# A change to a kernel

A Trainium2 kernel in raw Bass. Each change is traced through the code before it is run; then its result is given, and at the end why.

## The inputs

From the reference program:

~~~python
kernel_name = 'mk_recurrent_d1_jaxref_r2_12dc44'
~~~

The reference program's inputs, by name, type and shape:

~~~text
L0_attn_x: float32 [4, 1024, 1024]
L0_attn_qkv_w: float32 [3072, 1024]
L0_attn_qkv_norm_w: float32 [1024]
L0_attn_proj_w: float32 [1024, 1024]
L0_attn_proj_norm_w: float32 [1024]
L0_attn_norm_w: float32 [1024]
L0_attn_s: float32 [16]
L0_ffn_weight: float32 [1024, 1024]
L0_ffn_bias: float32 [1024]
~~~

## The kernel

This version passes the check below. Parts that the changes do not touch are left out, as marked.

~~~python
from contextlib import ExitStack
import concourse.bass as bass
from concourse import mybir
ALU = mybir.AluOpType
ACT = mybir.ActivationFunctionType
AX_X = mybir.AxisListType.X
F32 = mybir.dt.float32
F32R = mybir.dt.float32r
F16 = mybir.dt.float16
F8 = mybir.dt.float8e4
P = 128
BANK = 512
T = 128
CHUNKS = 2
BT = CHUNKS * T
# ... lines 16 to 27 left out
def program(nc, x, qkv_w, proj_w, decay, ffn_w, ffn_b, norm_cols, x_turned, out):
    batch, seq, C = x.shape
    H = decay.shape[0]
    D = C // H
    NCB = C // P
    HALF = C // BANK
    CPH = NCB // HALF
    NB = batch * seq // BT
    NCHUNK = seq // T
    assert 2 * D == P and T == P and C == HALF * BANK and seq % BT == 0 and HALF == CHUNKS == 2
# ... lines 38 to 40 left out
    with ExitStack() as ctx:
# ... lines 42 to 45 left out
        def sem(name):
            return ctx.enter_context(nc.semaphore(name))
# ... lines 48 to 52 left out
        xt = sb("xt", [P, 4, C])
# ... lines 54 to 60 left out
        v_sum = sb("v_sum", [P, 2, CPH, BANK], F8)
        gate_even = sb("gate_even", [P, CHUNKS, C])
# ... lines 63 to 80 left out
        y_odd = sb("y_odd", [P, C])
        norm_rows = sb("norm_rows", [P, T, CHUNKS, 2])
        sum_hi = sb("sum_hi", [P, 3, CPH, T], F16)
        sum_lo = sb("sum_lo", [P, 3, CPH, T], F16)
        ffn_sum = sb("ffn_sum", [P, 3, CPH, BANK], F8)
        v_sum_last = sb("v_sum_last", [P, CPH, BANK], F8)
        SUMS = 3 * CPH * T + 4 * CPH * BANK // 4
# ... lines 88 to 94 stand in the diff
        q_decay = arena[:, QL_OFF:QL_OFF + C].rearrange("p (r t) -> p r t", r=PR)
        k_decay = arena[:, QL_OFF + C:QL_OFF + 2 * C]
        state = arena[:, ST_OFF:SM_OFF].rearrange("p (k r e) -> p k r e", k=2, r=PR)
        scores_m = arena[:, SM_OFF:ARENA].rearrange("p (h e r t) -> p h e r t", h=HALF, e=2, r=CPH)
        b_turned = arena[:, SM_OFF:ARENA].rearrange("p (c j t) -> p c j t", c=CHUNKS, j=NCB)
        sq_sum = sb("sq_sum", [P, CHUNKS, 2, T])
        mask = sb("mask", [P, 2, PR, T])
# ... lines 102 to 122 left out
        bias_row = gate_even[0:1, 0, :]
# ... lines 124 to 131 left out
        NG = 4
        ring = ps("ring", [P, NG, BANK])
# ... lines 134 to 138 left out
        s_cols = sem("cols_loaded")
        s_bias, s_stok = sem("bias_loaded"), sem("s_tok_loaded")
        s_bias_ps, s_bias_made, s_peak_ps = sem("bias_spread_ps"), sem("bias_made"), sem("peak_ps")
        s_ident, s_iota, s_cut = sem("ident_made"), sem("iotas_made"), sem("mask_cut")
        s_state0 = sem("state_zeroed")
        s_ones, s_peak = sem("constants_set"), sem("peak_taken")
        s_cols_made, s_neg, s_tables = sem("cols_made"), sem("decay_negated"), sem("tables_made")
        s_exps = sem("exponents_made")
        s_w = [sem(f"w_loaded{i}") for i in range(RAW + 2)]
# ... lines 148 to 155 stand in the diff
            sem(n) for n in ("y_made", "y_turned", "a_hi_made", "a_lo_made", "b_full_made", "b_hi_made", "b_lo_made"))
        s_ffn, s_z, s_gate = sem("ffn_ps"), sem("z_made"), sem("gate_made")
        s_ysum, s_wsum = sem("y_summed"), sem("ffn_weights_summed")
        s_bw, s_bsum, s_bshi, s_bslo, s_vwsum = (
            sem(n) for n in ("b_weighed", "b_summed", "b_sum_hi_made", "b_sum_lo_made", "v_weights_summed"))
        s_vseed, s_vbase, s_vsum = sem("v_bank_begun"), sem("v_base_made"), sem("v_sum_made")
        s_zpart, s_zbase, s_zbias = sem("z_part_made"), sem("z_base_made"), sem("z_base_biased")
        s_qk, s_q, s_k, s_vps, s_v = sem("qk_ps"), sem("q_made"), sem("k_made"), sem("v_ps"), sem("v_made")
        s_ql, s_kt, s_kl, s_kv = sem("q_decayed"), sem("k_turned"), sem("k_decayed"), sem("kv_ps_made")
        s_sd, s_st = sem("state_decayed"), sem("state_made")
        s_sc, s_scm, s_o = sem("scores_ps"), sem("scores_masked"), sem("o_ps_made")
        s_sq, s_ohi, s_olo, s_sqw, s_red = (
            sem(n) for n in ("sq_made", "o_hi_made", "o_lo_made", "sq_weighted", "sq_summed"))
        s_sqt, s_gvar, s_gpow, s_gamma = sem("sq_total_ps"), sem("gamma_var"), sem("gamma_pow"), sem("gamma_diag")
        s_sum_cols = sem("sum_cols_made")
        s_xt = [sem(f"x_turned_loaded{c}") for c in range(CHUNKS)]
        s_norm_out, s_norm_in = sem("norm_stored"), sem("norm_rows_loaded")
        s_centred, s_yn = sem("y_centred"), sem("y_turned_made")
        s_ow, s_spread, s_os = sem("o_weighted"), sem("gamma_spread_ps"), sem("o_scaled")
        s_pr, s_m, s_add = sem("proj_ps"), sem("gated"), sem("out_added")
        s_add_last = sem("last_out_added")
# ... lines 177 to 187 stand in the diff
            return g % NCHUNK == 0
        def is_last(g):
            return g % NCHUNK == NCHUNK - 1
        def passes_on(g):
            return g - g // NCHUNK
        def takes_over(g):
            return g - (g + NCHUNK - 1) // NCHUNK
        def of_half(i, c, h):
            return chunk(i, c) * HALF + h + 1
        def of_ffn(i, c, h):
            return h * CHUNKS + c + 1 if i == 0 else of_half(i, c, h)
        PRODUCTS = ("p1", "p6", "p2", "p7", "p4", "p5", "p3")
        FACTORS = {"p1": ("a11", "w11"), "p2": ("a12", "w21"), "p3": ("S4", "w22"), "p4": ("a22", "T4"),
                   "p5": ("S1", "T1"), "p6": ("S2", "T2"), "p7": ("S3", "T3")}
        SHARED = {"p1": "p1", "p2": "p1", "p6": "p6", "p7": "p6", "p4": "p6", "p5": "p5", "p3": "p5"}
        V_PRODUCTS = ("p1", "p5", "p2", "p6", "p3", "p7", "p4")
# ... lines 204 to 213 left out
        def of_gate(i, c, h):
            return of_half(i, c, h) if i < 2 else of_z(i, c, h)
# ... lines 216 to 223 left out
        def v_at(i, c):
            if i < 2:
                return ((s_v, of_half(i, c, 1)),)
# ... lines 227 to 238 left out
        def v_weights_of(name):
# ... lines 240 to 244 left out
            return qkv_q[:, k * CPH:(k + 1) * CPH, 2 * C + n * BANK:2 * C + (n + 1) * BANK]
# ... lines 246 to 256 left out
        def weights_of(name):
# ... lines 258 to 260 left out
            return ffn_q[:, k * CPH:(k + 1) * CPH, n * BANK:(n + 1) * BANK]
# ... lines 262 to 310 left out
        for i in range(NB):
            if i > 0:
# ... lines 313 to 322 left out
                else:
                    ring_uses += [("v product", i, "p1"), ("v product", i, "p5"), ("v product", i, "p6")]
            for c in range(CHUNKS):
# ... lines 326 to 328 left out
                elif i > 1 and c == 0:
                    ring_uses += [("product", i, "p1"), ("product", i, "p6")]
                elif i > 1:
                    ring_uses.append(("product", i, "p5"))
# ... lines 333 to 341 left out
                else:
# ... lines 343 to 346 left out
                    for h in range(HALF):
                        ring_uses.append(("proj", i, 0, h))
                        if i == NB - 1:
                            ring_uses.append(("spread" if h else "total", NB - 1, 1))
        ring_uses += [("proj", NB - 1, 1, h) for h in range(HALF + 1)]
# ... lines 352 to 354 left out
        def bank_of(*use):
            if use[0] == "spread" and one_bank(*use[1:]):
                use = ("total", *use[1:])
            return ring_n[use] % NG
        def emptied(use):
# ... lines 360 to 362 left out
            if kind == "y":
                return s_alo, of_half(*use[1:])
            if kind == "b":
                return s_bf, of_half(*use[1:])
            if kind == "ffn":
                return s_z, of_ffn(*use[1:])
            if kind == "v product":
                by = {"p1": (s_v, 2 * CHUNKS * HALF + of_pair(use[1], 0)), "p5": (s_vsum, of_pair(use[1], 0)),
                      "p6": (s_v, 2 * CHUNKS * HALF + of_pair(use[1], 1))}
                return by[use[2]]
            if kind == "product":
                return s_z, of_z(use[1], *{"p1": (0, 0), "p6": (1, 0), "p5": (0, 1)}[use[2]])
            if kind == "qk":
                return (s_q, CPH * use[1] + use[2] + 1) if use[2] < CPH else (s_k, CPH * use[1] + use[2] - CPH + 1)
            if kind == "v":
                return s_v, of_half(*use[1:])
# ... lines 379 to 384 left out
            return s_m, of_half(*use[1:])
# ... lines 386 to 390 left out
        def summed_at_once(g):
            return g in (chunk(0, 0), chunk(1, 0), chunk(NB - 1, 1))
        def sums(g):
            return sum(not summed_at_once(k) for k in range(g + 1))
# ... lines 395 to 398 left out
        def o_parts(i, c):
            if (i, c) == (NB - 1, 1):
                return slice(0, CPH), slice(CPH, PR)
            return (slice(0, PR),)
        LAST_COLUMNS = (slice(0, BANK), slice(BANK, BANK + BANK // 2), slice(BANK + BANK // 2, C))
        def over_tokens(col, n):
            return col.unsqueeze(2).to_broadcast([P, col.shape[1], n])
        def tensor_program(pe):
            def free_bank(*use):
                if (by := emptied_before(*use)) is not None:
                    pe.wait_ge(*by)
                return bank_of(*use)
            def mean(which):
# ... lines 412 to 414 left out
                else:
                    to = ring[:, free_bank("mean", which), 0:1]
                pe.wait_ge(s_tot, tot_at[which])
                pe.matmul(to, mean_sq[:, :], wtot[:, which:which + 1], start=True, stop=True).then_inc(s_tot_ps, 1)
            def spread_bias():
# ... lines 420 to 422 left out
                for half in range(HALF):
                    pe.matmul(att_bank(half), mean_sq[0:1, :], bias_row[:, half * BANK:(half + 1) * BANK],
# ... lines 425 to 433 left out
            def turn_y(i, c, half, again=False):
                pe.wait_ge(s_y, turns(i, c, again) + 1)
                b = free_bank("b" if again else "y", i, c, half)
                for j in range(CPH):
                    cb = half * CPH + j
                    ins = pe.transpose(ring[:, b, j * P:(j + 1) * P], y[:, cb * P:(cb + 1) * P], ident[:, :])
                ins.then_inc(s_yt, 1)
            def ffn(i, c, half):
                ts = slice(c * T, (c + 1) * T)
                cs = slice(half * BANK, (half + 1) * BANK)
                if i == 0:
                    pe.wait_ge(s_wout, w_n["ffn", (half + 1) * CPH - 1])
                pe.wait_ge(s_alo, of_half(i, c, 1))
# ... lines 447 to 452 left out
                else:
                    to = ring[:, free_bank("ffn", i, c, half), :]
                for cb in range(NCB):
                    for part in (a_hi, a_lo):
                        ins = pe.matmul(to, part[:, cb, ts], ffn_q[:, cb, cs],
                                        start=(cb == 0 and part is a_hi), stop=(cb == NCB - 1 and part is a_lo))
                ins.then_inc(s_ffn, 1)
            def product(i, name):
                if (i, name) == (2, "p1"):
# ... lines 462 to 465 left out
                if begins:
                    b = free_bank("product", i, name)
                else:
                    b = bank_of("product", i, SHARED[name])
# ... lines 470 to 475 left out
                for j in range(CPH):
                    for k, of in enumerate(part_of(part)):
                        ins = pe.matmul(ring[:, b, :], of[:, j, :], weights_of(weights)[:, j, :],
# ... lines 479 to 481 left out
            def v_product(i, name):
                if (i, name) == (2, "p1"):
# ... lines 484 to 487 left out
                if name in ("p1", "p5"):
                    b = free_bank("v product", i, name)
                else:
                    b = bank_of("v product", i, SHARED[name])
                if name in ("p2", "p6"):
                    pe.wait_ge(s_vseed, i - 1)
                elif name == "p3":
                    pe.wait_ge(s_vbase, 2 * (i - 2) + 1)
                elif name == "p7":
                    pe.wait_ge(s_vbase, 2 * (i - 2) + 2)
                elif name == "p4":
                    pe.wait_ge(s_vsum, of_pair(i, 1))
                for j in range(CPH):
                    for k, of in enumerate(b_part_of(part)):
                        ins = pe.matmul(ring[:, b, :], of[:, j, :], v_weights_of(weights)[:, j, :],
                                        start=(name in ("p1", "p5") and j == 0 and k == 0),
                                        stop=(j == CPH - 1 and k == 1), skip_group_check=True)
                ins.then_inc(s_vps, 1)
            def project_qk(i, j):
                if j == 0:
                    pe.wait_ge(s_blo, of_half(i, 1, 1))
                b = free_bank("qk", i, j)
                for e in range(2):
# ... lines 511 to 513 left out
                    for cb in range(NCB):
                        for part in (b_hi, b_lo):
                            ins = pe.matmul(ring[:, b, e * BT:(e + 1) * BT], qkv_q[:, cb, o:o + P], part[:, cb, :],
                                            start=(cb == 0 and part is b_hi), stop=(cb == NCB - 1 and part is b_lo))
                ins.then_inc(s_qk, 1)
            def project_v(i, c, half):
                ts = slice(c * T, (c + 1) * T)
                cs = slice(half * BANK, (half + 1) * BANK)
# ... lines 522 to 524 left out
                for cb in range(NCB):
                    for part in (b_hi, b_lo):
                        ins = pe.matmul(ring[:, b, :], part[:, cb, ts],
                                        qkv_q[:, cb, 2 * C + half * BANK:2 * C + (half + 1) * BANK],
# ... lines 529 to 549 left out
            def turn_k(i, c):
                for half in range(HALF):
                    b = free_bank("k", i, c, half)
                    for j in range(CPH):
                        ins = pe.transpose(ring[:, b, j * P:(j + 1) * P], k_t[:, half * CPH + j, c * T:(c + 1) * T],
# ... lines 555 to 594 left out
            def output_scale(i, c):
                b = free_bank("total", i, c)
                if summed_at_once(chunk(i, c)):
                    pe.wait_ge(s_sq, HALF * (chunk(i, c) + 1))
                    pe.wait_ge(s_sum_cols, 2)
                    for r in range(PR):
                        ins = pe.matmul(ring[:, b, 0:2], sq[:, 0, r, :], sum_cols[:, r, :],
# ... lines 602 to 605 left out
                for kind in range(2):
                    ins = pe.matmul(ring[:, b, kind:kind + 1], sq_sum[:, c, kind, :], mean_w[:, :],
                                    start=True, stop=True)
                ins.then_inc(s_sqt, 1)
            def spread_gamma(i, c):
                pe.wait_ge(s_gamma, chunk(i, c) + 1)
                b = bank_of("spread", i, c) if one_bank(i, c) else free_bank("spread", i, c)
                pe.matmul(ring[:, b, 0:T], mean_sq[:, :], diag[:, c, :], start=True, stop=True).then_inc(s_spread, 1)
            def project_out(i, c, half):
                cs = slice(half * BANK, (half + 1) * BANK)
# ... lines 616 to 619 left out
                for cb in range(NCB):
                    if (i, c, half, cb) == (NB - 1, 0, 1, CPH):
                        spread_gamma(i, 1)
                    for k, part in enumerate(o_halves(i, c)):
                        ins = pe.matmul(ring[:, b, :], part[:, cb, :], proj_q[:, cb, cs],
                                        start=(cb == 0 and k == 0), stop=(cb == NCB - 1 and k == 1))
                ins.then_inc(s_pr, 1)
            def project_out_last():
                i, c = NB - 1, 1
                for n, cs in enumerate(LAST_COLUMNS):
                    pe.wait_ge(s_olo, chunk(i, c) + 1)
                    b = free_bank("proj", i, c, n)
                    for cb in range(NCB):
                        if n == 0 and cb == CPH:
                            pe.wait_ge(s_olo, chunk(i, c) + 2)
                        for k, part in enumerate(o_halves(i, c)):
                            ins = pe.matmul(ring[:, b, 0:cs.stop - cs.start], part[:, cb, :], proj_q[:, cb, cs],
                                            start=(cb == 0 and k == 0), stop=(cb == NCB - 1 and k == 1))
                    ins.then_inc(s_pr, 1)
            def attention(i, c):
# ... lines 640 to 644 left out
                elif i > 1 and c == 0:
                    v_product(i, "p7")
                    product(i, "p1")
                    v_product(i, "p4")
                    product(i, "p6")
                elif i > 1:
                    product(i, "p4")
                    product(i, "p5")
# ... lines 653 to 656 left out
                if i > 1 and c == 1:
                    product(i, "p3")
                more = i + 1 < NB
# ... lines 660 to 672 left out
                if c == 0:
# ... lines 674 to 676 left out
                    elif i == 1:
                        project_v(1, 1, 1)
                    else:
                        product(i, "p2")
                        product(i, "p7")
# ... lines 682 to 712 left out
            for i in range(NB):
# ... lines 714 to 725 left out
                elif i > 1:
                    v_product(i, "p1")
# ... lines 728 to 734 left out
        def vector_program(dve):
            def sum_rows(key):
# ... lines 737 to 741 left out
                dve.tensor_reduce(wsum[:, col:col + 1], of, AX_X, ALU.add,
                                  apply_absolute_value=True).then_inc(s_abs_dve, 1)
            def mean(which):
# ... lines 745 to 748 left out
                dve.tensor_reduce(wtot[:, which:which + 1], wsum[:, first:first + N_SUMS[which]], AX_X,
                                  ALU.add).then_inc(s_tot, 1)
                scale, inv = wscale[:, 2 * which:2 * which + 1], wscale[:, 2 * which + 1:2 * which + 2]
                dve.wait_ge(s_tot_ps, tot_at[which])
                total = ffn_total if which == FFN else ring[:, bank_of("mean", which), 0:1]
# ... lines 754 to 756 left out
                dve.tensor_scalar(inv, scale, FFN_EPS if which == FFN else 0.0, None, ALU.add).then_inc(s_scale, 1)
                dve.wait_ge(s_scale, at + 2)
                dve.reciprocal(inv, inv).then_inc(s_scale, 1)
            def round_weights(key):
# ... lines 761 to 765 left out
                dve.tensor_scalar(raw_tile(slot), raw_tile(slot), wscale[:, 2 * which + 1:2 * which + 2], MAGIC,
                                  ALU.mult, ALU.add).then_inc(s_round, 1)
# ... lines 768 to 808 left out
            def norm_stats(i, c):
                g = chunk(i, c)
                k = ln[:, (i % 2) * CHUNKS + c, :]
                src = x_tile(i, c)
                dve.wait_ge(s_x[x_slot(i, c)], DMA * (x_turn(i, c) + 1))
                for half in range(HALF):
                    ins = dve.bn_stats(k[:, 6 * half:6 * half + 6], src[:, half * BANK:(half + 1) * BANK])
                ins.then_inc(s_stats, 1)
                dve.wait_ge(s_stats, 2 * g + 1)
                dve.bn_aggr(k[:, 12:14], k[:, 0:12]).then_inc(s_stats, 1)
                var, a, b = k[:, 13:14], k[:, 14:15], k[:, 15:17]
                dve.wait_ge(s_stats, 2 * g + 2)
                dve.tensor_scalar(a, var, LN_EPS, None, ALU.add).then_inc(s_lnvar, 1)
                dve.wait_ge(s_lnvar, 2 * g + 1)
                dve.scalar_tensor_tensor(out=b, in0=a.to_broadcast([P, 2]), scalar=F32_EPS,
                                         in1=var.to_broadcast([P, 2]), op0=ALU.mult, op1=ALU.add).then_inc(s_lnvar, 1)
            def normalise(i, c, again=False):
# ... lines 826 to 833 left out
                dve.tensor_scalar(y[:, :], x_tile(i, c), k[:, 12:13], k[:, 13:14],
# ... lines 835 to 844 left out
            def weigh_b(i, c, half, bank):
                n = of_half(i, c, half)
# ... lines 847 to 851 left out
                dve.tensor_tensor(b_of(i, c, half), bank, over_tokens(cols[:, 0, hs], T),
                                  ALU.mult).then_inc(s_bf, 1)
            def split_a(i, c, half):
                n = of_half(i, c, half)
                hs, ts = slice(half * CPH, (half + 1) * CPH), slice(c * T, (c + 1) * T)
                bank = ring[:, bank_of("y", i, c, half), :].rearrange("p (j t) -> p j t", j=CPH)
                dve.wait_ge(s_ahi, n)
                if i == 0:
                    weigh_b(i, c, half, bank)
                dve.tensor_tensor(a_lo[:, hs, ts], bank, a_hi[:, hs, ts], ALU.subtract).then_inc(s_alo, 1)
# ... lines 862 to 867 left out
            def sum_y(i, name):
                one, other, op, split = {"S1": ("a21", "a22", ALU.add, "a22"), "S3": ("a11", "a21", ALU.subtract, "a22"),
                                         "S2": ("S1", "a11", ALU.subtract, "a11"),
                                         "S4": ("a12", "S2", ALU.subtract, "a12")}[name]
                if name == "S1":
                    dve.wait_ge(s_blo, of_half(i, 1, 1))
# ... lines 874 to 880 left out
            def sum_b(i, name):
                one, other, op = {"S1": ("a21", "a22", ALU.add), "S3": ("a11", "a21", ALU.subtract),
# ... lines 883 to 891 left out
            def add_v(i, c):
                dve.wait_ge(s_vps, of_v_product(i, "p7" if c else "p3"))
                dve.wait_ge(s_vbase, 2 * (i - 2) + (1 if c else 2))
                v = v_tok[:, c, BANK:C]
                dve.scalar_tensor_tensor(out=v, in0=ring[:, bank_of("v product", i, "p6" if c else "p5"), :],
                                         scalar=wscale[:, 7:8], in1=v, op0=ALU.mult, op1=ALU.add).then_inc(s_vsum, 1)
            def take_b(i, c, half):
                bank = ring[:, bank_of("b", i, c, half), :].rearrange("p (j t) -> p j t", j=CPH)
# ... lines 900 to 902 left out
                weigh_b(i, c, half, bank)
            def split_b(i, c, half):
                hs, ts = slice(half * CPH, (half + 1) * CPH), slice(c * T, (c + 1) * T)
                dve.wait_ge(s_bhi, of_half(i, c, half))
# ... lines 907 to 915 left out
            def ffn_bias(i, c, half):
                cs = slice(half * BANK, (half + 1) * BANK)
                dve.wait_ge(s_ffn, of_ffn(i, c, half))
                if half == 0:
                    dve.wait_ge(s_beta, chunk(i, c) + 1)
                    if i > 1:
                        dve.wait_ge(s_add, of_half(i - 2, c, 1))
                if (i, c, half) == (0, 0, 0):
                    dve.wait_ge(s_bias_made, HALF)
                if (i, c, half) == (1, 0, 0):
# ... lines 926 to 937 stand in the diff
                    scalar=ln[:, (i % 2) * CHUNKS + c, 22:23], in1=bias[:, cs] if begins else gate,
                    op0=ALU.mult, op1=ALU.add)
                ins.then_inc(s_z if n is None else s_zpart, 1)
# ... lines 941 to 947 stand in the diff
                dve.wait_ge(s_zpart, of_zpart(i, 0))
                add_product(i, 0, 1, "p6", 1)
            def take_z11(i):
                dve.wait_ge(s_ffn, of_product(i, "p2"))
                add_product(i, 0, 0, "p1")
            def go_on_z22(i):
# ... lines 954 to 981 left out
            def decay_k(i, c):
                n = passes_on(chunk(i, c))
                heads = 2 * CPH
                for half in range(HALF):
# ... lines 986 to 990 left out
                    dve.tensor_tensor(
                        k_decay[:, half * BANK:(half + 1) * BANK].rearrange("p (h d) -> p h d", d=D),
                        ring[:, bank_of("k", i, c, half), :].rearrange("p (h d) -> p h d", d=D),
                        lam_k[:, half * heads:(half + 1) * heads].unsqueeze(2).to_broadcast([P, heads, D]),
                        ALU.mult).then_inc(s_kl, 1)
            def add_state(i, c):
# ... lines 997 to 1006 left out
                for e in range(2):
                    rows, cs = slice(e * D, (e + 1) * D), slice(e * D, (e + 1) * D)
                    to = state[rows, (n + 1) % 2, :, cs]
                    if is_first(g):
                        dve.tensor_copy(to, kv_ps[rows, :, :]).then_inc(s_st, 1)
                    else:
                        dve.tensor_tensor(to, to, kv_ps[rows, :, :], ALU.add).then_inc(s_st, 1)
# ... lines 1014 to 1024 left out
            def scale_o(i, c):
# ... lines 1026 to 1028 left out
                spread = ring[:, bank_of("spread", i, c), 0:T].unsqueeze(1)
# ... lines 1030 to 1037 left out
            def output_scale(i, c):
                g = chunk(i, c)
                k = og[:, c, :]
                bank = ring[:, bank_of("total", i, c), :]
                dve.wait_ge(s_sqt, g + 1)
                dve.tensor_scalar(k[:, 0:1], bank[:, 0:1], NORM_EPS, None, ALU.add).then_inc(s_gvar, 1)
                dve.wait_ge(s_gvar, 2 * g + 1)
                dve.scalar_tensor_tensor(out=k[:, 1:2], in0=k[:, 0:1], scalar=F32_EPS, in1=bank[:, 1:2],
                                         op0=ALU.mult, op1=ALU.add).then_inc(s_gvar, 1)
            def gate_out(i, c, half):
                n = of_half(i, c, half)
                cs = slice(half * BANK, (half + 1) * BANK)
                dve.wait_ge(s_pr, n)
# ... lines 1051 to 1062 stand in the diff
                dve.scalar_tensor_tensor(out=gate, in0=ring[:, bank_of("proj", NB - 1, 1, n), 0:cs.stop - cs.start],
                                         scalar=wscale[:, 10:11], in1=gate, op0=ALU.mult, op1=ALU.mult).then_inc(s_m, 1)
                dve.wait_ge(s_m, first + n)
                dve.tensor_tensor(o, o, gate, ALU.add).then_inc(s_add_last, 1)
            def attention(i, c):
                g = chunk(i, c)
                more = i + 1 < NB
# ... lines 1070 to 1085 left out
                if c == 1:
# ... lines 1087 to 1091 left out
                    elif more:
# ... lines 1093 to 1102 left out
                if c == 0:
# ... lines 1104 to 1109 left out
                    elif i > 1:
                        take_z11(i)
                        go_on_z22(i)
                else:
# ... lines 1114 to 1117 left out
                    gate_out(i, 0, 0)
# ... lines 1119 to 1122 left out
                    gate_out(i, 0, 1)
# ... lines 1124 to 1129 left out
            norm_stats(0, 0)
            norm_stats(0, 1)
# ... lines 1132 to 1150 left out
            norm_stats(1, 0)
            ffn_bias(0, 0, 0)
            norm_stats(1, 1)
# ... lines 1154 to 1185 left out
            for key in proj_loads:
                round_weights(key)
            for i in range(NB):
                if i > 1:
                    low_part(i, "a22")
                    sum_y(i, "S1")
# ... lines 1192 to 1197 stand in the diff
                    low_part(i, "a12")
                    sum_y(i, "S4")
                if i > 0:
                    scale_o(i - 1, 1)
                if i > 1:
                    low_part(i, "S1")
                    low_part(i, "S3")
# ... lines 1205 to 1210 stand in the diff
                        sum_b(i, "S3")
                        sum_b(i, "S2")
                        sum_b(i, "S4")
                    gate_out(i - 1, 1, 0)
                    if i > 1:
                        low_b_sum(i, "S1")
                        low_b_sum(i, "S3")
# ... lines 1218 to 1229 stand in the diff
                attention(i, 1)
            for n, cs in enumerate(LAST_COLUMNS):
                gate_last(n, cs)
        def scalar_program(act):
            def sum_rows(key):
                col, n, tiles = sum_col[key], sum_act[key], tiles_of[key]
# ... lines 1236 to 1252 left out
            def take_bias():
                for half in range(HALF):
                    act.wait_ge(s_bias_ps, half + 1)
                    act.activation(bias[:, half * BANK:(half + 1) * BANK], att_bank(half), ACT.Copy,
# ... lines 1257 to 1268 left out
            def high_a(i, c, half):
                hs, ts = slice(half * CPH, (half + 1) * CPH), slice(c * T, (c + 1) * T)
                bank = ring[:, bank_of("y", i, c, half), :].rearrange("p (j t) -> p j t", j=CPH)
# ... lines 1272 to 1274 left out
                act.activation(a_hi[:, hs, ts], bank, ACT.Copy).then_inc(s_ahi, 1)
            def high_part(i, name):
# ... lines 1277 to 1285 left out
                act.activation(part_of(name)[0], y_of(name), ACT.Copy).then_inc(s_ahi, 1)
            def weigh_b(i, c):
                act.wait_ge(s_o, HALF * (chunk(i - 1, 1) + 1))
                act.wait_ge(s_yn, of_turned(i, c))
                for cb in range(NCB):
                    ins = act.activation(b_turned[:, c, cb, :], y_turned[c][:, cb, :], ACT.Copy, scale=cols[:, 0, cb:cb + 1])
                ins.then_inc(s_bw, 1)
            def high_b_sum(i, name):
# ... lines 1294 to 1296 left out
                act.activation(b_part_of(name)[0], b_of_quarter(name), ACT.Copy).then_inc(s_bshi, 1)
            def begin_v_bank(i):
                act.wait_ge(s_vps, of_v_product(i, "p1"))
                act.wait_ge(*emptied_before("v product", i, "p6"))
                act.activation(ring[:, bank_of("v product", i, "p6"), :], ring[:, bank_of("v product", i, "p1"), :],
                               ACT.Copy).then_inc(s_vseed, 1)
            def begin_v(i, c):
                act.wait_ge(s_vps, of_v_product(i, "p5" if c else "p6"))
                act.activation(v_tok[:, c, BANK:C], ring[:, bank_of("v product", i, "p5" if c else "p6"), :],
                               ACT.Copy, scale=wscale[:, 7:8]).then_inc(s_vbase, 1)
            def take_v(i, c):
                act.wait_ge(s_vps, of_v_product(i, "p4" if c else "p2"))
                act.activation(v_tok[:, c, 0:BANK], ring[:, bank_of("v product", i, "p6" if c else "p1"), :],
                               ACT.Copy, scale=wscale[:, 7:8]).then_inc(s_v, 1)
# ... lines 1311 to 1318 stand in the diff
                if i > 2:
                    act.wait_ge(s_vps, of_v_product(i - 1, "p4" if c else "p2"))
                elif i > 0:
                    act.wait_ge(s_vps, of_half(i - 1, c, 1))
                if i > 1:
                    act.wait_ge(s_yn, of_turned(i, c))
                    for cb in range(hs.start, hs.stop):
                        ins = act.activation(b_hi[:, cb, ts], y_turned[c][:, cb, :], ACT.Copy,
                                             scale=cols[:, 0, cb:cb + 1])
                    ins.then_inc(s_bhi, 1)
                    return
                act.wait_ge(s_bf, of_half(i, c, half))
                act.activation(b_hi[:, hs, ts], b_of(i, c, half), ACT.Copy).then_inc(s_bhi, 1)
            def silu(i, c, half):
# ... lines 1333 to 1339 stand in the diff
                act.wait_ge(s_qk, PR * i + j + 1)
                if i == 0 and j == 0:
                    act.wait_ge(s_scale, ALPHA)
                bank = ring[:, b, :].rearrange("p (r t) -> p r t", r=2)
                if j in (0, CPH) and i > 0:
                    act.wait_ge(s_sc, HALF * chunk(i, 0))
                if j < CPH:
# ... lines 1347 to 1349 left out
                    elif j == 0:
                        act.wait_ge(s_ql, HALF * takes_over(chunk(i, 0)))
                    act.activation(q_t[:, r:r + 2, :], bank, ACT.Copy, scale=wscale[:, 7:8]).then_inc(s_q, 1)
                else:
# ... lines 1354 to 1356 left out
                    elif j == CPH:
                        act.wait_ge(s_kt, HALF * passes_on(chunk(i, 0)))
                    act.activation(k_t[:, r:r + 2, :], bank, ACT.Copy, scale=wscale[:, 7:8]).then_inc(s_k, 1)
            def v_out(i, c, half):
                act.wait_ge(s_vps, of_half(i, c, half))
# ... lines 1362 to 1365 left out
                act.activation(v_tok[:, c, half * BANK:(half + 1) * BANK], ring[:, bank_of("v", i, c, half), :],
                               ACT.Copy, scale=wscale[:, 7:8]).then_inc(s_v, 1)
# ... lines 1368 to 1377 left out
            def high_o(i, c):
                if (i, c) == (NB - 1, 1):
                    act.wait_ge(s_vps, of_v_product(i, "p4"))
                elif c == 1:
                    act.wait_ge(s_pr, of_half(i, 0, 1))
                elif i > 0:
                    act.wait_ge(s_pr, of_half(i - 1, 1, 1))
                for n, rs in enumerate(o_parts(i, c)):
                    act.wait_ge(s_os, chunk(i, c) + n + 1)
                    act.activation(o_halves(i, c)[0][:, rs, :], ow[:, rs, :], ACT.Copy).then_inc(s_ohi, 1)
            def attention(i, c):
                more = i + 1 < NB
# ... lines 1390 to 1395 left out
                elif i > 1:
                    silu(i, 1, 0)
                    silu(i, 1, 1)
                elif i == 1:
# ... lines 1400 to 1409 left out
                if c == 1:
# ... lines 1411 to 1413 left out
                    elif i == 0:
# ... lines 1415 to 1421 left out
                if c == 0:
# ... lines 1423 to 1425 left out
                    elif i == 1:
# ... lines 1427 to 1474 left out
            for i in range(NB):
# ... lines 1476 to 1495 left out
                elif i > 1:
# ... lines 1497 to 1500 left out
                    if i + 1 < NB:
# ... lines 1502 to 1505 left out
            high_o(NB - 1, 1)
        def gpsimd_program(pool):
            def norm_scale(i, c):
                g = chunk(i, c)
                k = ln[:, (i % 2) * CHUNKS + c, :]
                if g == 0:
                    pool.wait_ge(s_ones, 4)
                pool.wait_ge(s_lnvar, 2 * g + 2)
                pool.tensor_tensor(k[:, 17:20], k[:, 14:17], halves[:, 0:3], ALU.pow).then_inc(s_rms, 1)
                pool.wait_ge(s_rms, g + 1)
                pool.tensor_scalar(k[:, 13:14], k[:, 18:19], Y_SCALE, None, ALU.mult).then_inc(s_rho, 1)
                pool.tensor_tensor(k[:, 21:22], k[:, 17:18], k[:, 19:20], ALU.mult).then_inc(s_amp, 1)
                if i > 0:
                    ffn_scale(i, c)
            def split_b(i, c, half):
                hs, ts = slice(half * CPH, (half + 1) * CPH), slice(c * T, (c + 1) * T)
                pool.wait_ge(s_bhi, of_half(i, c, half))
# ... lines 1523 to 1540 left out
            def sum_v_weights(name):
                if name == "T1":
                    pool.wait_ge(s_blo, of_half(1, 1, 1))
                else:
                    if name == "T3":
                        pool.wait_ge(s_vps, of_half(1, 1, 1))
                    pool.wait_ge(s_vwsum, ("T1", "T2", "T4", "T3").index(name))
                one, other = {"T1": ("w12", "w11"), "T2": ("w22", "T1"), "T4": ("w21", "T2"), "T3": ("w22", "w12")}[name]
# ... lines 1549 to 1555 stand in the diff
                pool.tensor_tensor(gate[:, 1, 0:BANK], gate[:, 1, 0:BANK], bias[:, 0:BANK], ALU.add).then_inc(s_zbias, 1)
            def decay_q(i, c, half):
                g = chunk(i, c)
                if is_first(g):
                    return
                n = takes_over(g)
                hs = slice(half * CPH, (half + 1) * CPH)
# ... lines 1563 to 1569 left out
            def decay_state(i, c):
                g = chunk(i, c)
                n = passes_on(g)
                if i + 1 < NB:
# ... lines 1574 to 1576 left out
                for e in range(2):
                    rows, cs = slice(e * D, (e + 1) * D), slice(e * D, (e + 1) * D)
                    pool.tensor_tensor(state[rows, (n + 1) % 2, :, cs], state[rows, n % 2, :, cs],
                                       lam_T[rows, :].unsqueeze(2).to_broadcast([D, PR, D]), ALU.mult).then_inc(s_sd, 1)
                    pool.wait_ge(s_sd, 2 * (n - g // NCHUNK - 1) + e + 1)
            def sum_squares(i, c):
# ... lines 1583 to 1591 left out
                for step, m in enumerate((PR // 2, PR // 4)):
                    pool.wait_ge(s_sqw, 3 * n + step + 1)
                    pool.tensor_tensor(sq[:, :, 0:m, :], sq[:, :, 0:m, :], sq[:, :, m:2 * m, :],
                                       ALU.add).then_inc(s_sqw, 1)
# ... lines 1596 to 1598 left out
                pool.tensor_tensor(sq_sum[:, c, :, :], sq[:, :, 0, :], sq[:, :, 1, :], ALU.add).then_inc(s_red, 1)
# ... lines 1600 to 1602 left out
                pool.wait_ge(s_gvar, 2 * g + 2)
                pool.tensor_tensor(k[:, 2:3], k[:, 1:2], halves[:, 3:4], ALU.pow).then_inc(s_gpow, 1)
                pool.wait_ge(s_gpow, g + 1)
                if g >= CHUNKS:
                    pool.wait_ge(s_spread, g - CHUNKS + 1)
                pool.tensor_scalar(diag[:, c, :], ident[:, :], k[:, 2:3], O_SCALE * C, ALU.mult, ALU.mult).then_inc(s_gamma, 1)
            def add_out(i, c, half):
# ... lines 1610 to 1616 stand in the diff
                if i == 1:
                    for name in (("T1", "T2", "T4"), ("T3",))[c]:
                        sum_v_weights(name)
                if c == 1:
                    sum_squares(i, 0)
                if not is_first(g) and not is_last(g):
                    decay_state(i, c)
# ... lines 1624 to 1628 left out
                else:
                    output_scale(i, 0)
                    if more and i > 0:
                        pool.wait_ge(s_blo, of_half(i + 1, 1, 1))
                    sum_squares(i, 1)
                    if not more:
                        output_scale(i, 1)
                        add_out(i, 0, 0)
                        add_out(i, 0, 1)
# ... lines 1638 to 1647 left out
            norm_scale(0, 0)
            norm_scale(0, 1)
            ffn_scale(0, 0)
            ffn_scale(0, 1)
            norm_scale(1, 0)
            norm_scale(1, 1)
# ... lines 1654 to 1657 left out
            pool.wait_ge(s_blo, of_half(0, 1, 1))
# ... lines 1659 to 1661 left out
                                   heads[:, e, :].unsqueeze(2).to_broadcast([P, PR, T]), ALU.mult).then_inc(s_exps, 1)
            pool.tensor_tensor(lam_q[:, :, :], t_row.unsqueeze(1).to_broadcast([P, PR, T]),
                               over_tokens(s_pair[:, :], T), ALU.mult).then_inc(s_exps, 1)
            pool.wait_ge(s_tables, TABLES - 1)
            pool.affine_select(out=mask[:, :, :, :], in_=mask[:, :, :, :], compare_op=ALU.is_ge, fill=0.0, base=0,
                               pattern=[[0, 2], [0, PR], [1, T]], channel_multiplier=-1).then_inc(s_cut, 1)
            pool.wait_ge(s_wout, w_n["qkv", QKV_TILES - 1])
# ... lines 1669 to 1684 stand in the diff
                attention(i, 0)
                attention(i, 1)
        def sync_program(sync):
            def load_weights(kind, t):
                slot, last = slot_of[kind, t], last_in_slot[kind, t]
                if last is not None:
                    sync.wait_ge(s_wout, w_n[last])
                elif slot == RAW:
                    sync.wait_ge(s_yt, HALF * turns(1, 1) + HALF)
                elif slot == RAW + 1:
                    sync.wait_ge(s_blo, of_half(0, 1, 1))
                w = {"ffn": ffn_w, "qkv": qkv_w, "proj": proj_w}[kind]
                sync.dma_start(raw_tile(slot), w[t * P:(t + 1) * P, :]).then_inc(s_w[slot], DMA)
            def load_x(i, c):
                row = (i * CHUNKS + c) * T
                if x_turn(i, c) > 0:
# ... lines 1701 to 1706 stand in the diff
                if i > 2:
                    sync.wait_ge(s_alo, of_part(i - 1, "S4"))
                    sync.wait_ge(s_blo, of_half(i - 1, c, 1))
                elif c == 0:
                    sync.wait_ge(s_yt, HALF * (turns(1, 1, True) + 1))
                else:
                    sync.wait_ge(s_wout, w_n[proj_loads[-1]])
                to = y_turned[c].rearrange("p j t -> p (j t)")
                sync.dma_start(to, x_turned[row:row + P, :]).then_inc(s_xt[c], DMA)
            def spread_norm(i):
                n = i - 1
                sync.wait_ge(s_rho, chunk(i, 1) + 1)
                if n > 1:
                    sync.wait_ge(s_norm_in, DMA * (n - 1))
                    sync.wait_ge(s_yn, of_turned(i - 1, 1))
                else:
                    sync.wait_ge(s_wout, w_n[proj_loads[-1]])
                k = (i % 2) * CHUNKS
                sync.dma_start(norm_out, ln[:, k:k + CHUNKS, 12:14]).then_inc(s_norm_out, DMA)
                sync.wait_ge(s_norm_out, DMA * n)
                sync.dma_start(norm_rows[:, :, :, :], norm_out.partition_broadcast(P)).then_inc(s_norm_in, DMA)
            def store(i, c):
                row = (i * CHUNKS + c) * T
                if (i, c) == (NB - 1, 1):
                    for n, cs in enumerate(LAST_COLUMNS):
                        sync.wait_ge(s_add_last, n + 1)
                        sync.dma_start(out_rows[row:row + T, cs], x_tile(i, c)[:, cs]).then_inc(s_out[x_slot(i, c)], DMA)
# ... lines 1734 to 1741 stand in the diff
                load_weights(kind, t)
            load_x(1, 0)
            load_x(1, 1)
            for kind, t in qkv_loads:
                load_weights(kind, t)
            for kind, t in proj_loads:
# ... lines 1748 to 1764 stand in the diff
        vector_program(nc.vector)
        scalar_program(nc.scalar)
        gpsimd_program(nc.gpsimd)
        sync_program(nc.sync)
def laid_out(inputs):
    import numpy as np
# ... lines 1771 to 1798 left out
~~~

## The check

Each version is built for the chip and then run in the instruction-level simulator with its race detector on. The run must end, and the outputs must be finite and agree with the reference within bounds. A version can fail by a data race, a semaphore race, a deadlock, NaN or inf, wrong values, a read of memory that it has not written, or a refusal by the build. The simulator fills memory that was never written with NaN and refuses most reads of bytes that still belong to an earlier tile. The race detector takes semaphore waits and drains, with what follows from them, as order. Queue order serves between TensorE's matmuls and transposes, except in the row-tile case below; on another engine it does not order a compute instruction's write after an earlier compute instruction's read, whatever the distance. It also counts as data races, when nothing orders them, two engines on one PSUM bank and 32-partition quadrant, reads included; two matmuls from different row tiles of one tiling mode into one bank and quadrant; and two Pool instructions in which different Q7 cores both read or both write the same 16 partitions, the cores being counted from each operand's start partition. A wait on an engine's compute instruction covers its earlier compute instructions. Most reads of SBUF or PSUM bytes last written under another tensor's name are refused, padding included.

## Change 1, to the kernel above

~~~diff
--- before.py
+++ after.py
@@ -88,7 +88,6 @@
         x_third = sb("x_third", [P, C])
         assert ARENA + SQ + C + C + C + C + CHUNKS * 2 * T + SUMS + CHUNKS * C == RAW * C
         gate_odd = sb("gate_odd", [P, CHUNKS, C])
-        gates = (gate_even, gate_odd)
         q_t = arena[:, Q_OFF:K_OFF].rearrange("p (r t) -> p r t", r=PR)
         k_t = arena[:, K_OFF:V_OFF].rearrange("p (r t) -> p r t", r=PR)
         v_tok = arena[:, V_OFF:QL_OFF].rearrange("p (c n) -> p c n", c=CHUNKS)
@@ -148,8 +147,8 @@
         s_abs_dve, s_abs_act = sem("w_abs_dve"), sem("w_abs_act")
         s_round, s_wout = sem("w_rounded"), sem("w_out")
         s_tot, s_tot_ps, s_scale = sem("w_total"), sem("w_total_ps"), sem("w_scale")
-        s_x = [sem(f"x_loaded{k}") for k in range(5)]
-        s_out = [sem(f"out_stored{k}") for k in range(5)]
+        s_x = [sem(f"x_loaded{k}") for k in range(6)]
+        s_out = [sem(f"out_stored{k}") for k in range(6)]
         s_stats, s_lnvar, s_rms, s_rho, s_amp, s_beta = (
             sem(n) for n in ("ln_stats", "ln_var", "ln_pow", "ln_rho", "ln_amp", "ln_beta"))
         s_y, s_yt, s_ahi, s_alo, s_bf, s_bhi, s_blo = (
@@ -177,11 +176,18 @@
         def chunk(i, c):
             return i * CHUNKS + c
         def x_slot(i, c):
-            return i % 2 if c == 0 else 2 + i % 3
+            if c == 1:
+                return 2 + i % 3
+            return i % 2 if i < 4 else (5, 0, 1)[(i - 4) % 3]
         def x_tile(i, c):
-            return xt[:, x_slot(i, c), :] if x_slot(i, c) < 4 else x_third[:, :]
+            k = x_slot(i, c)
+            return xt[:, k, :] if k < 4 else x_third[:, :] if k == 4 else gate_odd[:, 0, :]
         def x_turn(i, c):
-            return i // 2 if c == 0 else i // 3
+            return sum(x_slot(k, c) == x_slot(i, c) for k in range(i))
+        def gate_of(i):
+            return gate_odd if i == 1 else gate_even
+        def gate_left(i):
+            return 0 if i == 2 else i - 1
         def o_halves(i, c):
             return (b_hi[:, :, 0:T], b_lo[:, :, 0:T]) if (i, c) == (NB - 1, 1) else (o_hi[:, :, :], o_lo[:, :, :])
         def is_first(g):
@@ -926,12 +932,12 @@
                     dve.wait_ge(s_wout, w_n["qkv", NCB + 1])
                 bank = att_bank(HALF * c + half) if early_bank(i, c, half) else ring[:, bank_of("ffn", i, c, half), :]
                 dve.scalar_tensor_tensor(
-                    out=gates[i % 2][:, c, cs], in0=bank,
+                    out=gate_of(i)[:, c, cs], in0=bank,
                     scalar=ln[:, (i % 2) * CHUNKS + c, 22:23], in1=bias[:, cs],
                     op0=ALU.mult, op1=ALU.add).then_inc(s_z, 1)
             def add_product(i, c, half, bank, n=None):
                 cs = slice(half * BANK, (half + 1) * BANK)
-                gate = gates[i % 2][:, c, cs]
+                gate = gate_of(i)[:, c, cs]
                 begins = (c, n) == (0, 0) or (c, half) == (0, 0)
                 ins = dve.scalar_tensor_tensor(
                     out=gate, in0=ring[:, bank_of("product", i, bank), :],
@@ -941,7 +947,7 @@
             def begin_z12(i):
                 dve.wait_ge(s_ffn, of_product(i, "p1"))
                 dve.wait_ge(s_beta, chunk(i, 0) + 1)
-                dve.wait_ge(s_add, of_half(i - 2, 0, 1))
+                dve.wait_ge(s_add, of_half(gate_left(i), 0, 1))
                 add_product(i, 0, 1, "p1", 0)
             def go_on_z12(i):
                 dve.wait_ge(s_ffn, of_product(i, "p6"))
@@ -1051,12 +1057,12 @@
                 if n == 1:
                     dve.wait_ge(s_scale, OUT_SCALED)
                 dve.wait_ge(s_gate, of_gate(i, c, half))
-                gate = gates[i % 2][:, c, cs]
+                gate = gate_of(i)[:, c, cs]
                 dve.scalar_tensor_tensor(out=gate, in0=ring[:, bank_of("proj", i, c, half), :],
                                          scalar=wscale[:, 10:11], in1=gate,
                                          op0=ALU.mult, op1=ALU.mult).then_inc(s_m, 1)
             def gate_last(n, cs):
-                gate, o = gates[(NB - 1) % 2][:, 1, cs], x_tile(NB - 1, 1)[:, cs]
+                gate, o = gate_of(NB - 1)[:, 1, cs], x_tile(NB - 1, 1)[:, cs]
                 first = of_half(NB - 1, 1, 0)
                 dve.wait_ge(s_pr, first + n)
                 dve.wait_ge(s_gate, of_gate(NB - 1, 1, min(n, 1)))
@@ -1192,6 +1198,9 @@
                     sum_y(i, "S3")
                 if i > 0:
                     output_scale(i - 1, 1)
+                    if 2 < i < NB - 1:
+                        norm_stats(i + 1, 0)
+                        norm_stats(i + 1, 1)
                 if i > 1:
                     low_part(i, "a11")
                     sum_y(i, "S2")
@@ -1205,6 +1214,9 @@
                     low_part(i, "S2")
                 if i > 0:
                     split_o(i - 1, 1)
+                    if i in (1, 2):
+                        norm_stats(i + 1, 0)
+                        norm_stats(i + 1, 1)
                     if i > 1:
                         low_part(i, "S4")
                         sum_b(i, "S1")
@@ -1218,12 +1230,9 @@
                         low_b_sum(i, "S2")
                         low_b_sum(i, "S4")
                     if i + 1 < NB:
-                        norm_stats(i + 1, 0)
-                        norm_stats(i + 1, 1)
-                    gate_out(i - 1, 1, 1)
-                    if i + 1 < NB:
                         centre(i + 1, 0)
                         centre(i + 1, 1)
+                    gate_out(i - 1, 1, 1)
                     if i > 1:
                         add_v(i, 0)
                 attention(i, 0)
@@ -1311,8 +1320,8 @@
             def base_z(i):
                 act.wait_ge(s_zpart, of_zpart(i, 0))
                 act.wait_ge(s_beta, chunk(i, 1) + 1)
-                act.wait_ge(s_add, of_half(i - 2, 1, 1))
-                act.activation(gates[i % 2][:, 1, 0:BANK], ring[:, bank_of("product", i, "p1"), :], ACT.Copy,
+                act.wait_ge(s_add, of_half(gate_left(i), 1, 1))
+                act.activation(gate_of(i)[:, 1, 0:BANK], ring[:, bank_of("product", i, "p1"), :], ACT.Copy,
                                scale=ln[:, (i % 2) * CHUNKS + 1, 22:23]).then_inc(s_zbase, 1)
             def high_b(i, c, half):
                 hs, ts = slice(half * CPH, (half + 1) * CPH), slice(c * T, (c + 1) * T)
@@ -1333,7 +1342,7 @@
                 n = of_half(i, c, half)
                 cs = slice(half * BANK, (half + 1) * BANK)
                 act.wait_ge(s_z, of_z(i, c, half))
-                gate = gates[i % 2][:, c, cs]
+                gate = gate_of(i)[:, c, cs]
                 act.activation(gate, gate, ACT.Silu).then_inc(s_gate, 1)
             def qk_out(i, j):
                 b = bank_of("qk", i, j)
@@ -1549,7 +1558,7 @@
                 pool.tensor_tensor(v_weights_of(name), v_weights_of(one), v_weights_of(other), ALU.subtract,
                                    saturate=False).then_inc(s_vwsum, 1)
             def bias_z(i):
-                gate = gates[i % 2]
+                gate = gate_of(i)
                 pool.wait_ge(s_zbase, i - 1)
                 pool.tensor_tensor(gate[:, 1, BANK:C], gate[:, 1, 0:BANK], bias[:, BANK:C], ALU.add).then_inc(s_zbias, 1)
                 pool.wait_ge(s_zbias, HALF * (i - 2) + 1)
@@ -1610,7 +1619,7 @@
                 cs = slice(half * BANK, (half + 1) * BANK)
                 o = x_tile(i, c)[:, cs]
                 pool.wait_ge(s_m, of_half(i, c, half))
-                pool.tensor_tensor(o, o, gates[i % 2][:, c, cs], ALU.add).then_inc(s_add, 1)
+                pool.tensor_tensor(o, o, gate_of(i)[:, c, cs], ALU.add).then_inc(s_add, 1)
             def attention(i, c):
                 g = chunk(i, c)
                 more = i + 1 < NB
@@ -1669,16 +1678,16 @@
             pool.memset(state, 0.0).then_inc(s_state0, 1)
             for i in range(NB):
                 if i > 0:
+                    add_out(i - 1, 0, 0)
+                    add_out(i - 1, 0, 1)
                     output_scale(i - 1, 1)
+                    if i + 1 < NB:
+                        norm_scale(i + 1, 0)
+                        norm_scale(i + 1, 1)
                     if i == 1:
                         for name in ("T1", "T2", "T4", "T3"):
                             sum_weights(name)
-                    add_out(i - 1, 0, 0)
-                    add_out(i - 1, 0, 1)
                     add_out(i - 1, 1, 0)
-                    if i + 1 < NB:
-                        norm_scale(i + 1, 0)
-                        norm_scale(i + 1, 1)
                     add_out(i - 1, 1, 1)
                     decay_q(i, 0, 0)
                     decay_q(i, 0, 1)
@@ -1701,6 +1710,8 @@
                     sync.wait_ge(s_out[x_slot(i, c)], DMA * x_turn(i, c))
                 elif x_slot(i, c) == 4:
                     sync.wait_ge(s_wout, w_n[proj_loads[-1]])
+                elif x_slot(i, c) == 5:
+                    sync.wait_ge(s_add, of_half(1, 1, 1))
                 sync.dma_start(x_tile(i, c), x_rows[row:row + T, :]).then_inc(s_x[x_slot(i, c)], DMA)
             def load_turned(i, c):
                 row = (i * CHUNKS + c) * P
@@ -1734,8 +1745,11 @@
                     return
                 sync.wait_ge(s_add, of_half(i, c, 1))
                 sync.dma_start(out_rows[row:row + T, :], x_tile(i, c)).then_inc(s_out[x_slot(i, c)], DMA)
-                if i + 2 + c < NB:
-                    load_x(i + 2 + c, c)
+                ahead = 2 if c == 0 and i < 2 else 3
+                if i + ahead < NB:
+                    load_x(i + ahead, c)
+                if (i, c) == (1, 1):
+                    load_x(4, 0)
             load_x(0, 0)
             load_x(0, 1)
             for kind, t in ffn_loads:
@@ -1748,17 +1762,19 @@
                 load_weights(kind, t)
             load_x(2, 1)
             for i in range(1, NB):
+                store(i - 1, 0)
+                if 2 < i < NB - 1:
+                    spread_norm(i + 1)
                 if i + 1 < NB:
                     for c in range(CHUNKS):
                         load_turned(i + 1, c)
-                store(i - 1, 0)
-                if i + 1 < NB:
+                if i < 3:
                     spread_norm(i + 1)
                 store(i - 1, 1)
             for c in range(CHUNKS):
                 store(NB - 1, c)
             for c in range(CHUNKS):
-                for i in range(NB - 2 - c, NB):
+                for i in range(NB - 3, NB):
                     last = len(LAST_COLUMNS) - 1 if (i, c) == (NB - 1, 1) else 0
                     sync.wait_ge(s_out[x_slot(i, c)], DMA * (x_turn(i, c) + 1 + last))
         tensor_program(nc.tensor)
~~~

### Trace

1. The hunks, in order.
 - `gates` is removed.
 - `s_x` and `s_out` grow from 5 to 6.
 - `x_slot`, `x_tile` and `x_turn` are rewritten: slot 5 is `gate_odd[:, 0, :]`. `gate_of` and `gate_left` are new.
 - `ffn_bias`, `add_product`, `gate_out`, `gate_last`, `silu`, `bias_z` and `add_out` use `gate_of`.
 - `begin_z12` and `base_z` wait on `s_add` of `gate_left(i)`.
 - Vector: `norm_stats(i + 1, c)` moves earlier, and the centring goes before `gate_out(i - 1, 1, 1)`.
 - Pool: chunk-0 adds move first, and `norm_scale` comes earlier.
 - Sync: slot 5 waits on `s_add`. Look-ahead, store and spread order, and the final waits change.

2. Slots. Chunk 0 for i = 0..7 gives 0, 1, 0, 1, 5, 0, 1, 5, then 0, 1, 5 again. Turns are i=2: 1, i=3: 1, i=4: 0, i=5: 2 (blocks 0 and 2), i=6: 2, i=7: 1. Chunk 1 gives 2, 3, 4, 2, 3, 4 with turns i // 3, as before. The turn count equals the number of earlier stores on that slot.

3. Is each tile loaded exactly once? Chunk 0: (0,0) and (1,0) come at the start. `store(0,0)` loads (2,0), `store(1,0)` loads (3,0), and `load_x(4, 0)` follows `store(1,1)`. Then `store(2,0)` loads (5,0), `store(3,0)` loads (6,0) and `store(4,0)` loads (7,0). For (5,0) the wait is `s_out[0]` >= 32, covering blocks 0 and 2. For (7,0) it is `s_out[5]` >= 16, covering block 4. Chunk 1 keeps look-ahead 3 after three explicit loads. Nothing is loaded twice or omitted.

4. Can the load of (4,0) overwrite a live gate? `gate_odd` is now the gate of block 1 only. Its chunk 0 goes through `ffn_bias`, Silu, `gate_out(1,0,h)` and then `add_out(1,0,h)`. The load waits for `s_add` >= `of_half(1,1,1)` = 3*2+1+1 = 8, past both chunk-0 adds (6). Each add waited on `s_m`, which covers the vector write, and that waited on `s_gate`. The DMA is therefore behind every reader and writer. Later blocks take `gate_even`. Shape [P, C] matches the other tiles.

5. Does `gate_even` survive reuse in consecutive blocks? Block 3 begins with `begin_z12(3)`, waiting for `s_add` of (2,0,1) = 4*2+1+1 = 10. That covers both chunk-0 adds before either chunk-0 half is rewritten, since `take_z11` follows on the same vector queue. Chunk 1 begins in `base_z(3)` after `s_add` of (2,1,1) = 12. `bias_z` waits on `s_zbase`, so Pool's write comes after that wait too. For i=2, `gate_left` gives 0: required counts 2 and 4, since block 1 used `gate_odd`. The question closes at both writers.

6. Does the tighter wait form a cycle? `begin_z12(i)` needs Pool's `add_out(i-1,0,1)`, now first in Pool's block i. Its `s_m` comes from `gate_out(i-1,0,1)` in vector `attention(i-1,1)`. `base_z(i)` needs `add_out(i-1,1,1)`, hence `gate_out(i-1,1,1)`, issued by vector before `attention(i,0)`. Pool's intervening work is `output_scale(i-1,1)` and `norm_scale(i+1,*)`. Vector feeds both before that gate. The exact place of the ACT call is left out, but no printed wait returns to it.

7. Do the early statistics starve? i=1: `norm_stats(2,0)` needs slot 0. Sync does `store(0,0)` first, needing `s_add` 2 from Pool's first two instructions of the block, then loads (2,0). i=2: (3,0) is loaded after `store(1,0)`, now ahead of `load_turned(3)`. That order matters because `load_turned(3)` waits on `of_part(2, "S4")`, which vector makes after `norm_stats(3)`. Sync has already issued the x load, so no circle exists. i=3: (4,0) and (4,1) were loaded in sync's block 2, after `s_add` 8. i=4: (5,0) comes from `store(2,0)` and (5,1) from `store(2,1)`, both in sync's block 3. Last trip: i = NB-2 makes NB-1, and i = NB-1 makes none. Every block from 2 on gets exactly one pair, keeping the `s_stats` numbering.

8. Does centring before `gate_out(i-1,1,1)` wait for that gate? Centring needs the spread and turned loads. For i=1, 2 sync does `store(i-1,0)`, the turned loads, the spread, then `store(i-1,1)`. For i >= 3 the spread precedes the turned loads. `spread_norm(i+1)` needs `s_rho` from `norm_scale(i+1,1)`, placed ahead of `add_out(i-1,1,0)`, plus `s_yn` of block i, centred one trip earlier. The turned loads need S4 and `s_blo` of block i; S4 precedes centring on vector. Nothing waits on `store(i-1,1)`. The centring body is left out.

9. Does `norm_stats(i+1)` overwrite `ln` bytes of block i-1 in use? For block i-1 >= 2, columns 12:14 went out through `norm_out`, whose `s_norm_in` completion preceded centring of block i-1. Column 22 of block i-1 is read by vector and ACT while making z. `gate_out(i-1,0,h)` waits on the gates, and later vector work precedes the `s_lnvar` increment that Pool awaits. ACT's `base_z(i-1)` read is followed by `s_zbase`, `bias_z` and the z chain. `norm_rows` is protected by `s_yn` of block i, and `norm_out` by `s_norm_in`.

10. Spread order: `2 < i < NB - 1` covers blocks 4..NB-1, and `i < 3` covers 2 and 3. Thus n = i-1 stays consecutive and `DMA * n` is exact. The Trainium skill's DMA page says only the full multiple of 16 proves landing; each reused semaphore has its preceding transfer awaited before the next.

11. End: `range(NB - 3, NB)` visits three distinct slots per chunk, and the last tile adds 2 for its three column stores. Two extra semaphores are a small addition to the Trainium skill's 256, though the total cannot be formed here. No SBUF is added. A hidden use of `gates` cannot be seen; all printed uses are converted.

12. The riskiest new access is the DMA of x block 4 into `gate_odd`, closed by `sync.wait_ge(s_add, of_half(1, 1, 1))`. Next is consecutive `gate_even` reuse, closed by `gate_left`. The forecast is a pass, with residual risk in the omitted centring and scheduling lines.

Verdict before the run: it passes the check (chance of passing: 85 in 100).

### Result

The version passed the check.

## Why change 1 passed

A near version deadlocked:

~~~text
DeadlockException: Deadlock detected!
simulate(): machine quiescent with 17 timeline(s) still parked — deadlock:
  core 0 I-1011: parked on SemWait { wait: SyncWait { sync_type: semaphore, id: 206, ant_name: Some("o_lo_made"), wait_mode: sem_ge_imm, wait_value: Some(2), wait_reg: None }, receive_overhead_ns: 12 }
  core 0 I-11033: parked on SemWait { wait: SyncWait { sync_type: semaphore, id: 161, ant_name: Some("ln_stats"), wait_mode: sem_ge_imm, wait_value: Some(11), wait_reg: None }, receive_overhead_ns: 7 }
[cut]
~~~

From that version to this one:

~~~diff
--- before.py
+++ after.py
@@ -1199,8 +1199,7 @@
                 if i > 0:
                     output_scale(i - 1, 1)
-                    if i + 1 < NB:
+                    if 2 < i < NB - 1:
+                        norm_stats(i + 1, 0)
                         norm_stats(i + 1, 1)
-                        if i > 2:
-                            norm_stats(i + 1, 0)
                 if i > 1:
                     low_part(i, "a11")
@@ -1218,4 +1217,5 @@
                     if i in (1, 2):
                         norm_stats(i + 1, 0)
+                        norm_stats(i + 1, 1)
                     if i > 1:
                         low_part(i, "S4")
@@ -1764,15 +1764,11 @@
             for i in range(1, NB):
                 store(i - 1, 0)
-                if 2 < i + 1 < NB:
-                    if i > 2:
-                        spread_norm(i + 1)
+                if 2 < i < NB - 1:
+                    spread_norm(i + 1)
+                if i + 1 < NB:
                     for c in range(CHUNKS):
                         load_turned(i + 1, c)
-                    if i == 2:
-                        spread_norm(i + 1)
-                elif i == 1:
-                    for c in range(CHUNKS):
-                        load_turned(2, c)
-                    spread_norm(2)
+                if i < 3:
+                    spread_norm(i + 1)
                 store(i - 1, 1)
             for c in range(CHUNKS):
~~~

The easiest break is the vector engine's own counter. `norm_stats(i, c)` adds 2 to `s_stats` and waits for absolute values, `2 * g + 1` and `2 * g + 2`, so chunks must come in order of g.

The near version's message has `ln_stats` waiting for 11, which is g = 5, `norm_stats(2, 1)`. At i = 1 its `if i + 1 < NB` called `norm_stats(2, 1)` after `output_scale(0, 1)`, while `norm_stats(2, 0)` stood after `split_o(0, 1)` on the same queue. Four earlier calls leave 8; the new call's `bn_stats` makes 9. The two increments needed for 11 come from the call queued behind the wait. The other printed wait, `o_lo_made` at 2, is likely TensorE waiting for `split_o(0, 1)`, behind the same block. For i > 2 the near version also reversed the pair (not run that far).

This version calls c = 0 then c = 1, under `i in (1, 2)` or `2 < i < NB - 1`, so blocks 2 to NB - 1 get one ordered pair each. The rule comes from the code, confirmed by the message.

The tile loaded into `gate_odd[:, 0, :]` is held by `s_add` >= 8, past both of block 1's chunk-0 adds. Consecutive use of `gate_even` is held by `gate_left`, at 10 and 12 for block 3.

On a chip. No chip run of this version is shown, and a pass in the simulator leaves that open.

The trace in hindsight. The forecast was right. Step 7 decided it: it placed each pair of statistics and said that one pair per block keeps "the `s_stats` numbering". It did not spell out that c = 1 before c = 0 would block the queue on itself.

Step 8 is false in "Nothing waits on `store(i-1,1)`": `store(1, 1)` issues the loads of (4, 1) and (4, 0), for which `norm_stats(4, c)` waits through `s_x`; step 7 says where they are loaded.

Step 10 is too broad in "each reused semaphore has its preceding transfer awaited before the next": the last tile's three column stores go out on one `s_out` semaphore with no wait between them on that semaphore. Only the final wait, for the full total, covers them.

Steps 6, 8 and 9 leaned on left-out call order or the left-out centring body. The pass settles those doubts for the simulator.

To carry over. When calls that wait for absolute values of their own engine's counter are moved or split, list them in issue order and compare each waited value with the increments already queued ahead of it.
